# A change to a kernel

A Trainium2 kernel in Tile. Each change is traced through the code before it is run; then its result is given, and at the end why.

## The inputs

From the reference program:

~~~python
kernel_name = 'mk_xattn_ffn_d2_seqx_r8_b64c0d'
~~~

The reference program's inputs, by name, type and shape:

~~~text
x: float32 [16, 128, 256]
fside_S2_0: float32 [128]
ctx_2048: float32 [16, 128, 256]
L0_xattn_k: float32 [16, 256]
L0_ffn_W: float32 [256, 256]
L0_ffn_bias: float32 [256]
L0_ffn_rw1: float32 [64, 256]
L0_ffn_rb1: float32 [64]
L0_ffn_rw2: float32 [32, 64]
L0_ffn_rb2: float32 [32]
L0_ffn_A: float32 [16, 16, 256]
L0_ffn_B: float32 [16, 256, 16]
L0_ffn_gates: float32 [16]
L1_xattn_wq: float32 [256, 256]
L1_xattn_bq: float32 [256]
L1_xattn_wkv: float32 [512, 256]
L1_xattn_bkv: float32 [512]
L1_xattn_wp: float32 [256, 256]
L1_xattn_bp: float32 [256]
L1_ffn_router_w: float32 [32, 256]
L1_ffn_expert_bias: float32 [32]
L1_ffn_gate_w: float32 [32, 128, 256]
L1_ffn_up_w: float32 [32, 128, 256]
L1_ffn_down_w: float32 [32, 256, 128]
L1_ffn_shared_gate_w: float32 [128, 256]
L1_ffn_shared_up_w: float32 [128, 256]
L1_ffn_shared_down_w: float32 [256, 128]
~~~

## The kernel

This version passes the check below.

~~~python
from contextlib import ExitStack
import concourse.bass as bass
import concourse.tile as tile
from concourse import mybir
from concourse.masks import make_identity
from concourse._compat import with_exitstack
F32 = mybir.dt.float32
U32 = mybir.dt.uint32
I32 = mybir.dt.int32
ET = mybir.EngineType
AF = mybir.ActivationFunctionType
ALU = mybir.AluOpType
AX = mybir.AxisListType
P = 128
B = 16
S = 128
D = 256
NC2 = D // P
NH = 8
NF = S // NH
G = 4
NG = B // G
GT = G * S
E0, R0 = 16, 16
RH = 64
HEADS, DH = 16, 16
HW = 32
E1, TOPK, HID = 32, 4, 128
T = B * S
NDYN = T * TOPK // P - 1
NBLK = E1 + NDYN
RB = T // P
NRB = E1 * RB + 1
ZB = 4
XW = D + 2
NO_ROW = 2 * T * TOPK
EPS = 1e-5
ROUND = 12582912.0
RSQRT_BITS = float(0x5F3759DF)
@with_exitstack
def kernel_body(
    ctx: ExitStack,
    tc: tile.TileContext,
    x,
    ctxT,
    kpad,
    skip,
    rw1T,
    rb1,
    rw2T,
    rb2,
    gates,
    AT,
    WT,
    BT,
    bias0,
    wq,
    bq,
    wkvT,
    bk,
    bv,
    wp,
    bp,
    rwT,
    ebias,
    moe_w,
    out,
):
    nc = tc.nc
    V, A, PE, GP = nc.vector, nc.scalar, nc.tensor, nc.gpsimd
    keep = ctx.enter_context(tc.tile_pool(name="keep", bufs=1))
    psum = {}
    def open_psum(name, **banks):
        if psum:
            psum.pop("pool").__exit__(None, None, None)
        pool = tc.tile_pool(name=name, bufs=1, space=bass.MemoryType.PSUM, reuse_waits="tile")
        psum.update(pool=pool, tiles=pool.__enter__(), banks=banks)
    def bank(tag, name):
        return psum["tiles"].tile([P, 512], F32, tag=tag, name=name, bufs=psum["banks"][tag])
    def ps_a(name):
        return bank("a", name)
    def ps_b(name):
        return bank("b", name)
    def ps_c(name):
        return bank("c", name)
    open_psum("ps_conv", a=4, b=2, c=2)
    flip = [0]
    def evacuate(dst, src):
        flip[0] ^= 1
        if flip[0]:
            V.tensor_copy(dst, src)
        else:
            A.copy(dst, src)
    ident = keep.tile([P, P], F32, name="ident")
    make_identity(nc, ident)
    flipped = keep.tile([P, P], F32, name="flipped")
    GP.memset(flipped, 0.0)
    GP.affine_select(
        out=flipped, in_=flipped, compare_op=ALU.not_equal, fill=1.0,
        base=1 - P, pattern=[[1, P]], channel_multiplier=1,
    )
    minus_round = keep.tile([P, 1], F32, name="minus_round")
    GP.memset(minus_round, -ROUND)
    iota_u = keep.tile([P, E1], U32, name="iota_u")
    GP.iota(iota_u, pattern=[[1, E1]], base=0, channel_multiplier=0)
    iota_f = keep.tile([P, E1], F32, name="iota_f")
    V.tensor_copy(iota_f, iota_u)
    tri = keep.tile([P, P], F32, name="tri")
    GP.memset(tri, 1.0)
    GP.affine_select(
        out=tri, in_=tri, compare_op=ALU.is_gt, fill=0.0,
        base=0, pattern=[[1, P]], channel_multiplier=-1,
    )
    ones = keep.tile([P, P], F32, name="ones")
    GP.memset(ones, 1.0)
    upto = keep.tile([E1, 2, E1], F32, name="upto")
    GP.memset(upto, 1.0)
    GP.affine_select(
        out=upto[:, 0, :], in_=upto[:, 0, :], compare_op=ALU.is_ge, fill=0.0,
        base=0, pattern=[[1, E1]], channel_multiplier=-1,
    )
    V.tensor_copy(upto[:, 1, :], ident[:E1, :E1])
    row0 = keep.tile([P, E1], F32, name="row0")
    V.tensor_scalar(row0, iota_f, float(T), None, ALU.mult)
    full = keep.tile([P, RB - 1], F32, name="full")
    V.tensor_scalar(full, iota_f[:, 1:RB], float(P), None, ALU.mult)
    part_u = keep.tile([P, 1], U32, name="part_u")
    GP.iota(part_u, pattern=[[0, 1]], base=0, channel_multiplier=1)
    part_f = keep.tile([P, 1], F32, name="part_f")
    V.tensor_copy(part_f, part_u)
    def layernorm_stats(src, n, pool, name):
        mv = pool.tile([P, n, 2], F32, tag="ln_mv", name=f"mv_{name}")
        for j in range(n):
            st = pool.tile([P, 6], F32, tag="ln_st", name=f"st_{name}_{j}", bufs=4)
            V.bn_stats(st, src[:, j, :])
            V.bn_aggr(mv[:, j, :], st)
        hv = pool.tile([P, n], F32, tag="ln_hv", name=f"hv_{name}")
        V.tensor_scalar(hv, mv[:, :, 1], EPS, None, ALU.add)
        rs = pool.tile([P, n], F32, tag="ln_rs", name=f"rs_{name}")
        V.tensor_scalar(rs.bitcast(I32), hv.bitcast(I32), -0.5, RSQRT_BITS, ALU.mult, ALU.add)
        V.tensor_scalar(hv, hv, -0.5, None, ALU.mult)
        nb = pool.tile([P, n], F32, tag="ln_nb", name=f"nb_{name}")
        for _ in range(3):
            V.tensor_tensor(nb, rs, rs, ALU.mult)
            V.tensor_tensor(nb, nb, hv, ALU.mult)
            V.scalar_tensor_tensor(rs, nb, 1.5, rs, ALU.add, ALU.mult)
        V.scalar_tensor_tensor(nb, mv[:, :, 0], -1.0, rs, ALU.mult, ALU.mult)
        return rs, nb
    def normalize(dst, src, n, rs, nb):
        for j in range(n):
            A.activation(
                dst[:, j, :], src[:, j, :], AF.Identity, bias=nb[:, j : j + 1], scale=rs[:, j : j + 1]
            )
    def layernorm(dst, src, n, pool, name):
        rs, nb = layernorm_stats(src, n, pool, name)
        normalize(dst, src, n, rs, nb)
    def transpose_two(dst, src, j0, name, copy=None):
        pt = ps_b(f"pt_{name}_{j0}")
        ptv = pt.rearrange("p (j c s) -> p j c s", j=2, c=NC2)
        for j in range(2):
            for c in range(NC2):
                PE.transpose(ptv[:, j, c, :], src[:, j0 + j, c * P : (c + 1) * P], ident)
        (copy or evacuate)(dst[:, :, j0 : j0 + 2, :].rearrange("p c j s -> p j c s"), ptv)
    def transpose_pair(dst, src, name):
        for j0 in range(0, src.shape[1], 2):
            transpose_two(dst, src, j0, name)
    def quantize(dst, src, n, pool, name):
        am = pool.tile([P, n], F32, tag="q_am", name=f"am_{name}")
        V.tensor_reduce(am, src, AX.X, ALU.max, apply_absolute_value=True)
        sc = pool.tile([P, n], F32, tag="q_sc", name=f"sc_{name}")
        V.tensor_scalar(sc, am, 1.0 / 127.0, 1e-8, ALU.mult, ALU.max)
        rs = pool.tile([P, n], F32, tag="q_rs", name=f"rsc_{name}")
        V.reciprocal(rs, sc)
        for j in range(n):
            V.tensor_scalar(dst[:, j, :], src[:, j, :], rs[:, j : j + 1], ROUND, ALU.mult, ALU.add)
        return sc
    def unquantize(dst, n, sc):
        for j in range(n):
            V.tensor_scalar(
                dst[:, j, :], dst[:, j, :], ROUND, sc[:, j : j + 1], ALU.subtract, ALU.mult
            )
    xs_dram = tc.dram_tile([NRB * P, XW], F32, name="xs_dram")
    ys_dram = tc.dram_tile([T * TOPK, D], F32, name="ys_dram")
    x1 = [keep.tile([P, G, D], F32, name=f"x1_{g}") for g in range(NG)]
    rows_i = keep.tile([P, B, TOPK], I32, name="rows_i")
    hit = keep.tile([P, B, E1], F32, name="hit")
    before = keep.tile([P, B + 1, E1], F32, name="before")
    V.memset(before[:, 0, :], 0.0)
    result_u = keep.tile([P, B, TOPK], U32, name="result_u")
    GP.iota(result_u, pattern=[[P * TOPK, B], [1, TOPK]], base=0, channel_multiplier=TOPK)
    mid_pool = tc.tile_pool(name="mid", bufs=1)
    mid = mid_pool.__enter__()
    kTs = [mid.tile([P, NC2, 2, GT], F32, name=f"kT_{i}") for i in range(2)]
    vas = [mid.tile([P, G, HEADS, HW], F32, name=f"va_{i}") for i in range(2)]
    cT = mid.tile([P, NC2, B, S], F32, name="cT")
    cTf = cT.rearrange("p c b s -> p c (b s)")
    wkv_sb = mid.tile([P, NC2, 2 * D], F32, name="wkv_sb")
    bv_bc = mid.tile([P, D], F32, name="bv_bc")
    with tc.tile_pool(name="conv", bufs=1) as cp:
        xs = []
        for g in range(NG):
            t = cp.tile([P, G, D], F32, name=f"xs_{g}")
            nc.sync.dma_start(t, x[g * G : (g + 1) * G].rearrange("b s d -> s b d"))
            xs.append(t)
        HB = B // 2
        for hf in range(2):
            cols = slice(hf * HB * S, (hf + 1) * HB * S)
            A.dma_start(cTf[:, :, cols], ctxT[:, cols].rearrange("(c p) t -> p c t", p=P))
        tt = cp.tile([P, NF, D], F32, name="tt")
        row = kpad.shape[1]
        for f in range(0, NF, 2):
            tr = cp.tile([P, 2, D], F32, tag="tr", name=f"tr_{f}", bufs=3)
            nc.sync.dma_start(tr, bass.AP(kpad.tensor, f * row, [[1, P], [row, 2], [1, D]]))
            pt = ps_c(f"ptt_{f}")
            PE.matmul(pt, flipped, tr.rearrange("p f l -> p (f l)"), start=True, stop=True)
            evacuate(tt[:, f : f + 2, :].rearrange("p f l -> p (f l)"), pt)
        skip_bc = cp.tile([P, S], F32, name="skip_bc")
        A.dma_start(skip_bc, skip.partition_broadcast(P))
        def load(src, shape, name, pool=keep, eng=None):
            t = pool.tile(shape, F32, name=name)
            (eng or nc.sync).dma_start(t, src)
            return t
        chunked = "(c p) o -> p c o"
        nc.sync.dma_start(wkv_sb, wkvT.rearrange(chunked, p=P))
        bk_sb = load(bk, [P, NC2], "bk_sb")
        nc.sync.dma_start(bv_bc, bv.partition_broadcast(P))
        rw1_sb = load(rw1T.rearrange(chunked, p=P), [P, NC2, RH], "rw1_sb")
        rb1_sb = load(rb1, [RH, 1], "rb1_sb")
        rw2_sb = load(rw2T, [RH, E0], "rw2_sb")
        rb2_bc = load(rb2.partition_broadcast(P), [P, E0], "rb2_bc")
        gates_bc = load(gates.partition_broadcast(P), [P, E0], "gates_bc")
        at_sb = load(AT.rearrange(chunked, p=P), [P, NC2, E0 * R0], "at_sb")
        wt_sb = load(WT.rearrange(chunked, p=P), [P, NC2, D], "wt_sb")
        bt_sb = load(BT.rearrange(chunked, p=P), [P, NC2, D], "bt_sb")
        bias0_bc = load(bias0.partition_broadcast(P), [P, D], "bias0_bc")
        bq_sb = load(bq, [P, NC2], "bq_sb")
        bp_bc = load(bp.partition_broadcast(P), [P, D], "bp_bc")
        rw_sb = load(rwT.rearrange(chunked, p=P), [P, NC2, E1], "rw_sb")
        eb_bc = load(ebias.partition_broadcast(P), [P, E1], "eb_bc")
        rbg = keep.tile([P, E0], F32, name="rbg")
        GP.tensor_tensor(rbg, rb2_bc, gates_bc, ALU.add)
        odd = cp.tile([P, 1], U32, name="odd")
        V.tensor_scalar(odd, part_u, DH, None, ALU.bitwise_and)
        kq = keep.tile([P, 2], F32, name="kq")
        V.tensor_scalar(kq[:, 1:2], odd, 0.25 / DH, None, ALU.mult)
        V.tensor_scalar(kq[:, 0:1], kq[:, 1:2], -1.0, 0.25, ALU.mult, ALU.add)
        bkq = keep.tile([P, NC2, 2], F32, name="bkq")
        for i in range(2):
            V.tensor_scalar(bkq[:, :, i], bk_sb, kq[:, i : i + 1], None, ALU.mult)
        zero = cp.tile([P, 2 * XW], F32, name="zero")
        GP.memset(zero, 0.0)
        for e in range(E1):
            rows = xs_dram[e * T : e * T + ZB * P]
            nc.sync.dma_start(
                rows.rearrange("(m p n) d -> p m (n d)", p=P, n=2),
                zero.unsqueeze(1).to_broadcast([P, ZB // 2, 2 * XW]),
            )
        nc.sync.dma_start(xs_dram[E1 * T :], zero[:, :XW])
        vT = cp.tile([P, NC2, B, S], F32, name="vT")
        for g in range(NG):
            xn = cp.tile([P, G, D], F32, tag="xn1", name=f"xn1_{g}", bufs=2)
            layernorm(xn, xs[g], G, cp, f"a{g}")
            transpose_pair(vT[:, :, g * G : (g + 1) * G, :], xn, f"v{g}")
        oT = cp.tile([P, NC2, B, S], F32, name="oT")
        cube = [P, HB, NH, NH]
        for hf in range(2):
            bs = slice(hf * HB, (hf + 1) * HB)
            for f in range(NF):
                ch = slice(f * NH, (f + 1) * NH)
                kv = []
                for c in range(NC2):
                    t = cp.tile([P, 512], F32, tag=f"kv{c}", name=f"kv{c}_{hf}_{f}", bufs=3)
                    GP.tensor_tensor(
                        t.rearrange("p (b j i) -> p b j i", b=HB, j=NH),
                        vT[:, c, bs, ch].unsqueeze(2).to_broadcast(cube),
                        cT[:, c, bs, ch].unsqueeze(3).to_broadcast(cube),
                        ALU.mult,
                    )
                    kv.append(t)
                y = [ps_a(f"y{c}_{hf}_{f}") for c in range(NC2)]
                PE.matmul(y[0], tt[:, f, 0:P], kv[0], start=True, stop=True)
                PE.matmul(y[1], tt[:, f, P:D], kv[0], start=True, stop=False)
                PE.matmul(y[1], tt[:, f, 0:P], kv[1], start=False, stop=True)
                for c in range(NC2):
                    pr = cp.tile([P, 512], F32, tag="pr", name=f"pr{c}_{hf}_{f}", bufs=3)
                    prv = pr.rearrange("p (b j i) -> p b j i", b=HB, j=NH)
                    V.tensor_tensor(
                        prv,
                        y[c].rearrange("p (b j i) -> p b j i", b=HB, j=NH),
                        cT[:, c, bs, ch].unsqueeze(2).to_broadcast(cube),
                        ALU.mult,
                    )
                    V.tensor_reduce(oT[:, c, bs, ch], prv, AX.X, ALU.add)
            for c in range(NC2):
                flat = [P, HB, S]
                t1 = cp.tile(flat, F32, tag="sk1", name=f"sk1_{hf}_{c}", bufs=1)
                GP.tensor_tensor(t1, vT[:, c, bs, :], cT[:, c, bs, :], ALU.mult)
                GP.tensor_tensor(t1, t1, skip_bc.unsqueeze(1).to_broadcast(flat), ALU.mult)
                sk = cp.tile([P, HB * NF], F32, tag="sk", name=f"sk_{hf}_{c}", bufs=2)
                V.tensor_reduce(
                    sk, t1.rearrange("p b (f i) -> p (b f) i", i=NH), AX.X, ALU.add
                )
                t2 = cp.tile([P, HB * NF, NH], F32, tag="sk2", name=f"sk2_{hf}_{c}", bufs=1)
                GP.tensor_tensor(
                    t2,
                    cT[:, c, bs, :].rearrange("p b (f j) -> p (b f) j", j=NH),
                    sk.unsqueeze(2).to_broadcast([P, HB * NF, NH]),
                    ALU.mult,
                )
                ov = oT[:, c, bs, :].rearrange("p b (f j) -> p (b f) j", j=NH)
                GP.tensor_tensor(ov, ov, t2, ALU.add)
            for b0 in range(hf * HB, (hf + 1) * HB, 2):
                po = ps_b(f"po_{b0}")
                pov = po.rearrange("p (j c l) -> p j c l", j=2, c=NC2)
                for j in range(2):
                    for c in range(NC2):
                        PE.transpose(pov[:, j, c, :], oT[:, c, b0 + j, :], ident)
                g, j0 = divmod(b0, G)
                V.tensor_tensor(
                    x1[g][:, j0 : j0 + 2, :],
                    xs[g][:, j0 : j0 + 2, :],
                    po.rearrange("p (j d) -> p j d", j=2),
                    ALU.add,
                )
    sync_dep = mybir.DependencyInfo(mybir.DependencyClass.Sync, mybir.DependencyReason.DATA)
    scatters, results = [], []
    def apart(ins, group, done):
        tc.declare_no_dep(ins, group=group, reason="disjoint rows")
        tc.add_to_no_dep_group(group, ins)
        done.append(ins)
    def after(ins, done):
        for d in done:
            tc.add_manual_dep(ins, d.name, sync_dep, reason="rows of all")
    at_pool = tc.tile_pool(name="at", bufs=2, reuse_waits="tile")
    gw = at_pool.__enter__()
    rt_pool = tc.tile_pool(name="rt", bufs=2, side="right", reuse_waits="tile")
    rt = rt_pool.__enter__()
    for t in vas:
        GP.memset(t, 0.0)
        GP.memset(t[:, :, :, DH : DH + 1], 1.0)
    wsh = rt.tile([P, moe_w.shape[2]], F32, name="wsh", bufs=1)
    nc.sync.dma_start(wsh, moe_w[E1])
    acc = x1
    open_psum("ps_groups", s=3, b=2, v=1, c=2)
    def onehot(dst, idx, n, name):
        V.tensor_tensor(
            dst,
            iota_f[:, :n].unsqueeze(1).to_broadcast([P, G, n]),
            idx.unsqueeze(2).to_broadcast([P, G, n]),
            ALU.is_equal,
        )
    def top8(src, name, pool):
        n = src.shape[1]
        mx = pool.tile([P, n, 8], F32, tag="mx", name=f"mx_{name}")
        ix = pool.tile([P, n, 8], U32, tag="ix", name=f"ix_{name}")
        for j in range(n):
            V.max(mx[:, j, :], src[:, j, :])
            V.max_index(ix[:, j, :], mx[:, j, :], src[:, j, :])
        ixf = pool.tile([P, n, 8], F32, tag="ixf", name=f"ixf_{name}")
        V.tensor_copy(ixf, ix)
        return mx, ixf
    wdT = {nm: keep.tile([P, NC2, NC2, P], F32, name=f"{nm}_dT") for nm in ("wq", "wp")}
    wqdT, wpdT = [wdT[nm].rearrange("p c o s -> p c (o s)") for nm in ("wq", "wp")]
    def quantized_weights():
        for i, (nm, src) in enumerate((("wq", wq), ("wp", wp))):
            w = rt.tile([P, NC2, D], F32, tag=f"gu{i}", name=f"{nm}_sb", bufs=1)
            nc.sync.dma_start(w, src.rearrange("(c p) o -> p c o", p=P))
            wd = rt.tile([P, NC2, D], F32, tag="pick", name=f"{nm}_d", bufs=1)
            yield
            sc = quantize(wd, w, NC2, gw, nm)
            yield
            unquantize(wd, NC2, sc)
            yield
            yield
            transpose_pair(wdT[nm], wd, nm)
            yield
    def keys_values(t4):
        cols = slice(t4 * GT, (t4 + 1) * GT)
        for o in range(NC2):
            pk = ps_c(f"pk_{t4}_{o}")
            for c in range(NC2):
                PE.matmul(
                    pk, wkv_sb[:, c, o * P : (o + 1) * P], cTf[:, c, cols],
                    start=(c == 0), stop=(c == NC2 - 1),
                )
            V.tensor_scalar(
                kTs[t4 % 2][:, o, 0, :], pk, kq[:, 0:1], bkq[:, o, 0:1], ALU.mult, ALU.add
            )
            A.activation(
                kTs[t4 % 2][:, o, 1, :], pk, AF.Identity, bias=bkq[:, o, 1:2], scale=kq[:, 1:2]
            )
            yield
        for b in range(t4 * G, (t4 + 1) * G):
            pv = ps_c(f"pv_{b}")
            for c in range(NC2):
                PE.matmul(
                    pv[:, :D], cT[:, c, b, :], wkv_sb[:, c, D : 2 * D],
                    start=(c == 0), stop=(c == NC2 - 1),
                )
            V.tensor_tensor(
                vas[t4 % 2][:, b % G, :, 0:DH],
                pv[:, :D].rearrange("p (h d) -> p h d", d=DH),
                bv_bc.rearrange("p (h d) -> p h d", d=DH),
                ALU.add,
            )
            yield
    def prepare(g):
        xn = gw.tile([P, G, D], F32, tag="xn", name=f"xn2_{g}")
        rs, nb = layernorm_stats(x1[g], G, gw, f"b{g}")
        yield
        normalize(xn, x1[g], G, rs, nb)
        GP.tensor_tensor(x1[g], x1[g], bias0_bc.unsqueeze(1).to_broadcast([P, G, D]), ALU.add)
        yield
        xT = gw.tile([P, NC2, G, S], F32, tag="xT", name=f"xT2_{g}")
        yield
        for j0 in range(0, G, 2):
            transpose_two(xT, xn, j0, f"f{g}", A.copy)
            yield
        xTf = xT.rearrange("p c j s -> p c (j s)")
        ph = ps_c(f"ph_{g}")
        for c in range(NC2):
            PE.matmul(ph[:RH, :], rw1_sb[:, c, :], xTf[:, c, :], start=(c == 0), stop=(c == NC2 - 1))
        hT = gw.tile([RH, GT], F32, tag="hT", name=f"hT_{g}")
        A.activation(hT, ph[:RH, :], AF.Silu, bias=rb1_sb)
        yield
        yield
        pl = ps_c(f"pl_{g}")
        plv = pl[:, : G * E0].rearrange("p (j e) -> p j e", j=G)
        for j in range(G):
            PE.matmul(plv[:, j, :], hT[:, j * S : (j + 1) * S], rw2_sb, start=True, stop=True)
        small = [P, G, E0]
        lg = gw.tile(small, F32, tag="lg0", name=f"lg0_{g}")
        V.tensor_tensor(lg, plv, rbg.unsqueeze(1).to_broadcast(small), ALU.add)
        yield
        mx, ixf = top8(lg, f"r{g}", gw)
        yield
        df = gw.tile([P, G], F32, tag="df", name=f"df_{g}")
        V.tensor_tensor(df, mx[:, :, 1], mx[:, :, 0], ALU.subtract)
        e2 = gw.tile([P, G], F32, tag="e2", name=f"e2_{g}")
        A.activation(e2, df, AF.Exp)
        yield
        c1 = gw.tile([P, G], F32, tag="c1", name=f"c1_{g}")
        V.tensor_scalar(c1, e2, 1.0, None, ALU.add)
        V.reciprocal(c1, c1)
        c2 = gw.tile([P, G], F32, tag="c2", name=f"c2_{g}")
        V.tensor_tensor(c2, e2, c1, ALU.mult)
        co = gw.tile(small, F32, tag="co", name=f"co_{g}")
        oh = gw.tile(small, F32, tag="oh0", name=f"oh0_{g}")
        onehot(co, ixf[:, :, 0], E0, "co")
        V.tensor_tensor(co, co, c1.unsqueeze(2).to_broadcast(small), ALU.mult)
        onehot(oh, ixf[:, :, 1], E0, "oh")
        V.tensor_tensor(oh, oh, c2.unsqueeze(2).to_broadcast(small), ALU.mult)
        V.tensor_tensor(co, co, oh, ALU.add)
        wxs = {}
        for j0 in range(0, G, 2):
            pa = ps_c(f"pa_{g}_{j0}")
            pav = pa.rearrange("p (j e r) -> p j e r", j=2, e=E0)
            for j in range(2):
                for c in range(NC2):
                    PE.matmul(
                        pa[:, j * D : (j + 1) * D], xT[:, c, j0 + j, :], at_sb[:, c, :],
                        start=(c == 0), stop=(c == NC2 - 1),
                    )
            wx = gw.tile([P, 2, E0, R0], F32, tag="wx", name=f"wx_{g}_{j0}")
            V.tensor_tensor(
                wx, pav, co[:, j0 : j0 + 2, :].unsqueeze(3).to_broadcast([P, 2, E0, R0]), ALU.mult
            )
            wxs[j0] = wx
            yield
        yield
        for j0 in range(0, G, 2):
            wxT = gw.tile([P, NC2, 2, S], F32, tag="wxT", name=f"wxT_{g}_{j0}")
            transpose_two(wxT, wxs[j0].rearrange("p j e r -> p j (e r)"), 0, f"w{g}_{j0}", A.copy)
            yield
            pf = ps_c(f"pf_{g}_{j0}")
            for j in range(2):
                o = pf[:, j * D : (j + 1) * D]
                for c in range(NC2):
                    PE.matmul(o, xT[:, c, j0 + j, :], wt_sb[:, c, :], start=(c == 0), stop=False)
                for c in range(NC2):
                    PE.matmul(o, wxT[:, c, j, :], bt_sb[:, c, :], start=False, stop=(c == NC2 - 1))
            V.tensor_tensor(
                x1[g][:, j0 : j0 + 2, :], x1[g][:, j0 : j0 + 2, :],
                pf.rearrange("p (j d) -> p j d", j=2), ALU.add,
            )
            yield
        xn = gw.tile([P, G, D], F32, tag="xn", name=f"xn3_{g}")
        rs, nb = layernorm_stats(x1[g], G, gw, f"c{g}")
        yield
        normalize(xn, x1[g], G, rs, nb)
        GP.tensor_tensor(x1[g], x1[g], bp_bc.unsqueeze(1).to_broadcast([P, G, D]), ALU.add)
        yield
        yield
        sc = quantize(xn, xn, G, gw, f"x{g}")
        yield
        unquantize(xn, G, sc)
        yield
        yield
        xT = gw.tile([P, NC2, G, S], F32, tag="xT", name=f"xT3_{g}")
        for j0 in range(0, G, 2):
            transpose_two(xT, xn, j0, f"q{g}", A.copy)
            yield
        yield
        qT = gw.tile([P, NC2, GT], F32, tag="qT", name=f"qT_{g}", bufs=3)
        for o in range(NC2):
            pq = ps_c(f"pq_{g}_{o}")
            for c in range(NC2):
                PE.matmul(
                    pq, wqdT[:, c, o * P : (o + 1) * P], xT[:, c].rearrange("p j s -> p (j s)"),
                    start=(c == 0), stop=(c == NC2 - 1),
                )
            A.activation(qT[:, o, :], pq, AF.Identity, bias=bq_sb[:, o : o + 1])
        ready[g] = qT
        yield
    ready = {}
    def attention():
        n_steps = 4 * B
        exs, pts, eTs, pvs, ods, scs = {}, {}, {}, {}, {}, {}
        ss = {}
        for n in range(n_steps + 8):
            if n < n_steps:
                b, r = divmod(n, 4)
                g, j = divmod(b, G)
                if r % 2 == 0:
                    seq = slice(j * S, (j + 1) * S)
                    for i in range(2):
                        ss[n + i] = bank("s", f"s_{n + i}")
                    for c in range(NC2):
                        for i in range(2):
                            rows = slice((r + i) * HW, (r + i + 1) * HW)
                            PE.matmul(
                                ss[n + i][:, c * 2 * S : (c + 1) * 2 * S].rearrange("p (h m) -> p h m", h=2),
                                ready[g][rows, c, seq], kTs[g % 2][rows, c, :, seq],
                                start=True, stop=True, tile_position=((r + i) * HW, 0),
                            )
                sc = ss.pop(n)
                scv = sc.rearrange("p (a m) -> p a m", a=4)
                nm = gw.tile([P, 4], F32, tag="nm", name=f"nm_{n}", bufs=4)
                V.tensor_reduce(nm, scv, AX.X, ALU.max)
                ex = gw.tile([P, 4, S], F32, tag="ex", name=f"ex_{n}", bufs=4)
                V.tensor_tensor(
                    ex, scv, nm.unsqueeze(2).to_broadcast([P, 4, S]), ALU.subtract
                )
                A.activation(ex, ex, AF.Exp)
                exs[n] = ex
            m = n - 2
            if 0 <= m < n_steps:
                ex = exs.pop(m)
                pt = ps_b(f"pe_{m}")
                for a in range(4):
                    PE.transpose(pt[:, a * S : (a + 1) * S], ex[:, a, :], ident)
                eT = gw.tile([P, 4, S], F32, tag="eT", name=f"eT_{m}", bufs=3)
                A.copy(eT.rearrange("p a n -> p (a n)"), pt)
                eTs[m] = eT
            m = n - 3
            if 0 <= m < n_steps:
                b, r = divmod(m, 4)
                if r == 0:
                    pvs[b] = bank("v", f"pav_{b}")
                eT = eTs.pop(m)
                g, j = divmod(b, G)
                for a in range(4):
                    PE.matmul(
                        pvs[b][a * HW : (a + 1) * HW, r * S : (r + 1) * S],
                        vas[g % 2][:, j, a // 2 * NH + r * 2 + a % 2, :], eT[:, a, :], start=True, stop=True,
                        tile_position=(0, a * HW),
                    )
                if r == 3:
                    oh = gw.tile([P, 4, S], F32, tag="oh", name=f"oh_{b}", bufs=1)
                    A.copy(oh.rearrange("p r n -> p (r n)"), pvs.pop(b))
                    ods[b] = oh
            m = n - 4
            if 0 <= m < n_steps and m % 4 == 3:
                b = m // 4
                oh = ods.pop(b)
                po = ps_c(f"po_{b}")
                for r in range(4):
                    PE.transpose(po[:, r * S : (r + 1) * S], oh[:, r, :], ident)
                pov = po.rearrange("p (h d) -> p h d", d=HW)
                rd = gw.tile([P, HEADS], F32, tag="rd", name=f"rd_{b}")
                V.reciprocal(rd, pov[:, :, DH])
                ob = gw.tile([P, 1, D], F32, tag="ob", name=f"ob_{b}")
                V.tensor_tensor(
                    ob.rearrange("p one (h d) -> p (one h) d", d=DH), pov[:, :, 0:DH],
                    rd.unsqueeze(2).to_broadcast([P, HEADS, DH]), ALU.mult,
                )
                ods[b] = gw.tile([P, 1, D], F32, tag="od", name=f"od_{b}")
                scs[b] = quantize(ods[b], ob, 1, gw, f"o{b}")
            m = n - 6
            if 0 <= m < n_steps and m % 4 == 3:
                b = m // 4
                od = ods.pop(b)
                pt = ps_b(f"pot_{b}")
                for c in range(NC2):
                    PE.transpose(pt[:, c * P : (c + 1) * P], od[:, 0, c * P : (c + 1) * P], ident)
                oTb = gw.tile([P, NC2, S], F32, tag="oTb", name=f"oTb_{b}")
                A.activation(
                    oTb.rearrange("p c n -> p (c n)"), pt[:, :D], AF.Identity, bias=minus_round
                )
                ods[b] = oTb
            m = n - 7
            if 0 <= m < n_steps and m % 4 == 3:
                b = m // 4
                g, j = divmod(b, G)
                oTb = ods.pop(b)
                pp = ps_c(f"pp_{b}")
                for c in range(NC2):
                    PE.matmul(
                        pp[:, :D], oTb[:, c, :], wpdT[:, c, :], start=(c == 0), stop=(c == NC2 - 1)
                    )
                V.scalar_tensor_tensor(
                    acc[g][:, j, :], pp[:, :D], scs.pop(b), acc[g][:, j, :], ALU.mult, ALU.add
                )
            yield
    xT4s = {}
    def route(b0, n):
        g, j0 = divmod(b0, G)
        src = acc[g][:, j0 : j0 + n, :]
        m = 2 if b0 == B - 4 else G
        xe = rt.tile([P, m, TOPK, XW], F32, tag=f"xe{m}", name=f"xe_{b0}", bufs=1)[:, :n]
        rs, nb = layernorm_stats(src, n, rt, f"d{b0}")
        yield
        normalize(xe[:, :, 0, :D], src, n, rs, nb)
        yield
        for j in range(n):
            A.copy(xe[:, j, 1:, :D], xe[:, j, 0:1, :D].to_broadcast([P, TOPK - 1, D]))
        GP.tensor_copy(xe[:, :, :, D].bitcast(U32), result_u[:, b0 : b0 + n, :])
        yield
        if j0 == 0:
            xT4s[g] = rt.tile([P, NC2, G, S], F32, tag="xT4", name=f"xT4_{g}")
        xT4 = xT4s[g][:, :, j0 : j0 + n, :]
        for j in range(0, n, 2):
            transpose_two(xT4, xe[:, :, 0, :D], j, f"m{b0}", A.copy)
            yield
        yield
        pl = ps_c(f"pr_{b0}")
        plv = pl[:, : n * E1].rearrange("p (j e) -> p j e", j=n)
        for j in range(n):
            for c in range(NC2):
                PE.matmul(
                    plv[:, j, :], xT4[:, c, j, :], rw_sb[:, c, :],
                    start=(c == 0), stop=(c == NC2 - 1),
                )
        shape = [P, n, E1]
        def tmp(name):
            return rt.tile(shape, F32, tag=name, name=f"{name}_{b0}", bufs=1)
        z = tmp("z")
        yield
        V.tensor_copy(z, plv)
        yield
        e = tmp("e")
        A.activation(e, z, AF.Abs)
        A.activation(e, e, AF.Exp, scale=-1.0)
        yield
        u = tmp("u")
        V.tensor_scalar(u, e, 1.0, None, ALU.add)
        yield
        ln = tmp("ln")
        A.activation(ln, u, AF.Ln)
        V.tensor_scalar(u, u, 1.0, None, ALU.subtract)
        one = tmp("one")
        V.tensor_scalar(one, u, 0.0, None, ALU.is_equal)
        V.tensor_tensor(u, u, one, ALU.add)
        V.reciprocal(u, u)
        yield
        V.tensor_tensor(ln, ln, u, ALU.mult)
        V.tensor_tensor(ln, ln, one, ALU.add)
        V.tensor_tensor(ln, ln, e, ALU.mult)
        V.scalar_tensor_tensor(z, z, 0.0, ln, ALU.max, ALU.add)
        sco = tmp("sco")
        yield
        A.activation(sco, z, AF.Sqrt)
        yield
        bsc = tmp("bsc")
        V.tensor_tensor(bsc, sco, eb_bc.unsqueeze(1).to_broadcast(shape), ALU.add)
        _, ixf = top8(bsc, f"m{b0}", rt)
        yield
        four = [P, n, TOPK, E1]
        oh = rt.tile(four, F32, tag="oh4", name=f"oh4_{b0}", bufs=1)
        V.tensor_tensor(
            oh, iota_f.unsqueeze(1).unsqueeze(1).to_broadcast(four),
            ixf[:, :, :TOPK].unsqueeze(3).to_broadcast(four), ALU.is_equal,
        )
        tiles = slice(b0, b0 + n)
        V.tensor_reduce(hit[:, tiles, :], oh.rearrange("p j k e -> p j e k"), AX.X, ALU.add)
        for j in range(b0, b0 + n):
            V.tensor_tensor(before[:, j + 1, :], before[:, j, :], hit[:, j, :], ALU.add)
        yield
        pr = ps_c(f"prank_{b0}")
        prv = pr[:, : n * E1]
        PE.matmul(prv, tri, hit[:, tiles, :].rearrange("p j e -> p (j e)"), start=True, stop=False)
        PE.matmul(prv, ones, before[:, tiles, :].rearrange("p j e -> p (j e)"), start=False, stop=True)
        pick = rt.tile(four, F32, tag="pick", name=f"pick_{b0}", bufs=1)
        V.tensor_tensor(pick, oh, sco.unsqueeze(2).to_broadcast(four), ALU.mult)
        share = rt.tile([P, n, TOPK], F32, tag="share", name=f"share_{b0}")
        V.tensor_reduce(share, pick, AX.X, ALU.add)
        sm = rt.tile([P, n], F32, tag="sm", name=f"sm_{b0}")
        V.tensor_reduce(sm, share, AX.X, ALU.add)
        V.tensor_scalar(sm, sm, 1e-20, None, ALU.add)
        V.reciprocal(sm, sm)
        V.tensor_tensor(
            xe[:, :, :, D + 1], share, sm.unsqueeze(2).to_broadcast([P, n, TOPK]), ALU.mult
        )
        row = tmp("row")
        V.tensor_tensor(
            row, prv.rearrange("p (j e) -> p j e", j=n),
            row0.unsqueeze(1).to_broadcast(shape), ALU.add,
        )
        V.tensor_tensor(pick, oh, row.unsqueeze(2).to_broadcast(four), ALU.mult)
        rows_f = rt.tile([P, n, TOPK], F32, tag="rows_f", name=f"rows_f_{b0}")
        V.tensor_reduce(rows_f, pick, AX.X, ALU.add)
        V.tensor_copy(rows_i[:, tiles, :], rows_f)
        for j in range(n):
            for k in range(TOPK):
                d = GP.indirect_dma_start(
                    out=xs_dram, in_=xe[:, j, k, :], in_offset=None,
                    out_offset=bass.IndirectOffsetOnAxis(ap=rows_i[:, b0 + j, k : k + 1], axis=0),
                )
                apart(d.ins, "scatter", scatters)
        yield
    up0 = NC2 * 2 * HID
    def shared_expert(g):
        xT4 = xT4s.pop(g)
        wgu = wsh[:, :up0].rearrange("p (c w i) -> p c w i", c=NC2, w=2)
        xTf = xT4.rearrange("p c j s -> p c (j s)")
        gu = []
        for w in range(2):
            pgu = ps_c(f"pg{w}_{g}")
            for c in range(NC2):
                PE.matmul(pgu, wgu[:, c, w, :], xTf[:, c, :], start=(c == 0), stop=(c == NC2 - 1))
            t = rt.tile([P, GT], F32, tag=f"gu{w}", name=f"gus{w}_{g}", bufs=1)
            V.tensor_scalar(t, pgu, 7.0, -7.0, ALU.min, ALU.max)
            gu.append(t)
            yield
        gc, uc = gu
        A.activation(gc, gc, AF.Silu)
        V.tensor_tensor(uc, gc, uc, ALU.mult)
        yield
        for j0 in range(0, G, 2):
            pd = ps_c(f"pd_{g}_{j0}")
            for j in range(2):
                PE.matmul(
                    pd[:, j * D : (j + 1) * D],
                    uc[:, (j0 + j) * S : (j0 + j + 1) * S], wsh[:, up0 : up0 + D],
                    start=True, stop=True,
                )
            V.tensor_tensor(
                acc[g][:, j0 : j0 + 2, :], acc[g][:, j0 : j0 + 2, :],
                pd.rearrange("p (j d) -> p j d", j=2), ALU.add,
            )
            yield
    left = keep.tile([P, NBLK], F32, name="left")
    table = keep.tile([1, 2, P], I32, name="table")
    none = keep.tile([P, NBLK], I32, name="none")
    bits = keep.tile([P, NBLK], I32, name="bits")
    def block_table():
        pn = ps_c("pn")
        PE.matmul(pn[:E1, 0:1], before[:, B, :], ones[:, 0:1], start=True, stop=True)
        n = rt.tile([E1, 1], F32, name="n_e", bufs=1)
        yield
        V.tensor_copy(n, pn[:E1, 0:1])
        own = rt.tile([E1, E1], F32, name="own", bufs=1)
        V.tensor_scalar(own, ident[:E1, :E1], n, None, ALU.mult)
        pw = bank("v", "pw")
        PE.matmul(pw[:, :E1], ones[:E1, :], own, start=True, stop=True)
        yield
        V.tensor_copy(left[:, :E1], pw[:, :E1])
        over = rt.tile([E1, RB - 1], F32, name="over", bufs=1)
        V.tensor_scalar(over, full[:E1, :], n, None, ALU.is_lt)
        more = rt.tile([E1, 1], F32, name="more", bufs=1)
        V.tensor_reduce(more, over, AX.X, ALU.add)
        more_bc = rt.tile([E1, P], F32, name="more_bc", bufs=1)
        V.tensor_copy(more_bc, more.to_broadcast([E1, P]))
        pc = ps_c("pc")
        PE.matmul(pc[:, : 2 * E1], more_bc, upto.rearrange("p a e -> p (a e)"), start=True, stop=True)
        yield
        cm = rt.tile([P, 2, E1], F32, name="cm", bufs=1)
        V.tensor_copy(cm.rearrange("p a e -> p (a e)"), pc[:, : 2 * E1])
        past = rt.tile([P, E1], F32, name="past", bufs=1)
        V.tensor_scalar(past, cm[:, 0, :], part_f, None, ALU.is_le)
        er = rt.tile([P, 2], F32, name="er", bufs=1)
        V.tensor_reduce(er[:, 0:1], past, AX.X, ALU.add)
        V.tensor_tensor(past, past, cm[:, 1, :], ALU.mult)
        off = rt.tile([P, 1], F32, name="off", bufs=1)
        V.tensor_reduce(off, past, AX.X, ALU.add)
        V.scalar_tensor_tensor(off, off, -1.0, part_f, ALU.mult, ALU.add)
        V.tensor_scalar(off, off, 1.0, None, ALU.add)
        V.scalar_tensor_tensor(er[:, 1:2], er[:, 0:1], float(RB), off, ALU.mult, ALU.add)
        V.tensor_scalar(er[:, 1:2], er[:, 1:2], float(E1 * RB), None, ALU.min)
        of = rt.tile([P, E1], F32, name="of", bufs=1)
        V.tensor_scalar(of, iota_f, er[:, 0:1], None, ALU.is_equal)
        V.tensor_tensor(of, of, left[:, :E1], ALU.mult)
        rest = rt.tile([P, 1], F32, name="rest", bufs=1)
        V.tensor_reduce(rest, of, AX.X, ALU.add)
        V.scalar_tensor_tensor(rest, off, -float(P), rest, ALU.mult, ALU.add)
        more_own = rt.tile([NDYN, NDYN], F32, name="more_own", bufs=1)
        V.tensor_scalar(more_own, ident[:NDYN, :NDYN], rest[:NDYN, :], None, ALU.mult)
        PE.matmul(pw[:, E1:NBLK], ones[:NDYN, :], more_own, start=True, stop=True)
        yield
        V.tensor_copy(left[:, E1:NBLK], pw[:, E1:NBLK])
        V.tensor_scalar(er[:, 0:1], er[:, 0:1], float(E1 - 1), None, ALU.min)
        pe = ps_c("per")
        for i in range(2):
            PE.matmul(pe[0:1, i * P : (i + 1) * P], er[:, i : i + 1], ident, start=True, stop=True)
        yield
        V.tensor_copy(table.rearrange("p a q -> p (a q)"), pe[0:1, : 2 * P])
        free = rt.tile([P, NBLK], F32, name="free", bufs=1)
        V.tensor_scalar(free, left, part_f, None, ALU.is_le)
        V.tensor_scalar(none, free, float(NO_ROW), None, ALU.mult)
        V.tensor_scalar(bits, free, 1.0, None, ALU.subtract)
        yield
    xs_blocks = xs_dram.rearrange("(n p) d -> n p d", p=P)
    def load_rows(b, rb):
        xb = yp.tile([P, XW], F32, tag="xb", name=f"xb_{b}", bufs=14)
        ld = nc.sync.dma_start(xb, xs_blocks[rb].rearrange("n p d -> (n p) d"))
        after(ld.ins, scatters)
        return xb
    def turn(b, xb):
        pt = ps_b(f"xbt_{b}")
        for c in range(NC2):
            PE.transpose(pt[:, c * P : (c + 1) * P], xb[:, c * P : (c + 1) * P], ident)
        xbT = yp.tile([P, NC2, P], F32, tag="xbT", name=f"xbT_{b}", bufs=4)
        evacuate(xbT.rearrange("p c n -> p (c n)"), pt[:, :D])
        return xbT
    def hidden(b, xbT, w):
        pgu = ps_a(f"pgu_{b}")
        if b < E1:
            for i in range(2):
                for c in range(NC2):
                    PE.matmul(
                        pgu[:, i * P : (i + 1) * P], w((c * 2 + i) * HID, HID), xbT[:, c, :],
                        start=(c == 0), stop=(c == NC2 - 1),
                    )
        else:
            for c in range(NC2):
                PE.matmul(
                    pgu[:, : 2 * P], xbT[:, c, :], w(c * 2 * HID, 2 * HID),
                    start=(c == 0), stop=(c == NC2 - 1),
                )
        gu = yp.tile([P, 2, P], F32, tag="gu", name=f"gu_{b}", bufs=3)
        V.tensor_scalar(
            gu.rearrange("p w n -> p (w n)"), pgu[:, : 2 * P], 7.0, -7.0, ALU.min, ALU.max
        )
        A.activation(gu[:, 0, :], gu[:, 0, :], AF.Silu)
        hb = yp.tile([P, P], F32, tag="hb", name=f"hb_{b}", bufs=5)
        V.tensor_tensor(hb, gu[:, 0, :], gu[:, 1, :], ALU.mult)
        return hb
    def turn_hidden(b, hr):
        pt = ps_b(f"hbt_{b}")
        PE.transpose(pt[:, :P], hr, ident)
        hb = yp.tile([P, P], F32, tag="hbT", name=f"hbT_{b}", bufs=3)
        evacuate(hb, pt[:, :P])
        return hb
    def down(b, xb, hb, w):
        pd = ps_c(f"pdb_{b}")
        PE.matmul(pd[:, :D], hb, w(up0, D), start=True, stop=True)
        yb = yp.tile([P, D], F32, tag="yb", name=f"yb_{b}", bufs=16)
        A.activation(yb, pd[:, :D], AF.Copy, scale=xb[:, D + 1 : D + 2])
        ri = yp.tile([P, 1], I32, tag="ri", name=f"ri_{b}", bufs=16)
        V.tensor_scalar(
            ri, xb[:, D : D + 1].bitcast(I32), bits[:, b : b + 1], none[:, b : b + 1],
            ALU.bitwise_and, ALU.bitwise_or,
        )
        d = GP.indirect_dma_start(
            out=ys_dram, in_=yb, in_offset=None,
            out_offset=bass.IndirectOffsetOnAxis(ap=ri, axis=0),
            bounds_check=T * TOPK - 1, oob_is_err=False,
        )
        apart(d.ins, "results", results)
    def combine(g):
        for j in range(g * G, (g + 1) * G):
            yg = yp.tile([P, TOPK * D], F32, tag="yg", name=f"yg_{j}", bufs=6)
            eng = nc.sync if j % 2 else nc.scalar
            ld = eng.dma_start(
                yg, ys_dram[j * P * TOPK : (j + 1) * P * TOPK].rearrange("(p k) d -> p (k d)", p=P)
            )
            after(ld.ins, results)
            E = GP if j % 3 == 2 else V
            E.tensor_tensor(yg[:, : 2 * D], yg[:, : 2 * D], yg[:, 2 * D :], ALU.add)
            E.tensor_tensor(yg[:, :D], yg[:, :D], yg[:, D : 2 * D], ALU.add)
            E.tensor_tensor(acc[g][:, j % G, :], acc[g][:, j % G, :], yg[:, :D], ALU.add)
            if j % 2:
                nc.sync.dma_start(
                    out[j - 1 : j + 1].rearrange("b s d -> s b d"), acc[g][:, j % G - 1 : j % G + 1, :]
                )
    def chain(*stages):
        for stage in stages:
            yield from stage
    def turns(*stages):
        stages = list(stages)
        while stages:
            stages = [st for st in stages if next(st, stages) is not stages]
    def later(stage, n):
        for _ in range(n):
            yield
        yield from stage
    turns(prepare(0), later(prepare(1), 4), later(keys_values(0), 8), later(quantized_weights(), 8))
    attend = attention()
    behind = ahead = iter(())
    for g in range(NG):
        ahead = chain(
            ahead,
            keys_values(g + 1) if g + 1 < NG else (),
            prepare(g + 2) if g + 2 < NG else (),
        )
        for r in range(16):
            next(attend)
            if g and r == 7:
                behind = chain(behind, route((g - 1) * G, G), *([shared_expert(g - 1)] if g - 1 < 2 else []))
            for _ in range(2 if g + 1 < NG else 4):
                next(ahead, None)
                next(behind, None)
    turns(ahead)
    behind = chain(behind, route(B - 4, 2))
    turns(attend, behind, behind, behind)
    at_pool.__exit__(None, None, None)
    mid_pool.__exit__(None, None, None)
    wt_pool = ctx.enter_context(tc.tile_pool(name="wt", bufs=1, reuse_waits="tile"))
    wts = wt_pool.tile([P, E1, moe_w.shape[2]], F32, name="wts")
    EARLY = 12
    for e in range(EARLY):
        nc.sync.dma_start(wts[:, e, :], moe_w[e])
    turns(route(B - 2, 2))
    turns(block_table(), chain(shared_expert(NG - 2), shared_expert(NG - 1)))
    rt_pool.__exit__(None, None, None)
    open_psum("ps_blocks", a=4, b=2, c=2)
    yp = ctx.enter_context(tc.tile_pool(name="yp", bufs=1, reuse_waits="tile"))
    def own_weights(e):
        return lambda at, n: wts[:, e, at : at + n]
    def further_weights(q):
        e = nc.values_load(
            table[0:1, 0, q : q + 1], engines=[ET.PE], min_val=0, max_val=E1 - 1,
            skip_runtime_bounds_check_because="a count of experts",
        )
        return lambda at, n: wts[:, bass.ds(e, 1), at : at + n].rearrange("p o n -> p (o n)")
    def row_block(q):
        rb = nc.values_load(
            table[0:1, 1, q : q + 1], engines=[ET.SP], min_val=0, max_val=NRB - 1,
            skip_runtime_bounds_check_because="a block of the table",
        )
        return bass.ds(rb, 1)
    LEAD, TURN, LAG = 8, 2, 3
    xbs, xbTs, hbs, ws = {}, {}, {}, {}
    for i in range(-LEAD, NBLK + LAG):
        if 0 <= i < E1 - EARLY:
            A.dma_start(wts[:, EARLY + i, :], moe_w[EARLY + i])
        b = i + LEAD
        if b < NBLK:
            xbs[b] = load_rows(b, slice(b * RB, b * RB + 1) if b < E1 else row_block(b - E1))
        b = i + TURN
        if 0 <= b < NBLK:
            xbTs[b] = turn(b, xbs[b])
        if 0 <= i < NBLK:
            ws[i] = own_weights(i) if i < E1 else further_weights(i - E1)
            hbs[i] = hidden(i, xbTs.pop(i), ws[i])
        b = i - LAG + 1
        if E1 <= b < NBLK:
            hbs[b] = turn_hidden(b, hbs[b])
        b = i - LAG
        if 0 <= b < NBLK:
            down(b, xbs.pop(b), hbs.pop(b), ws.pop(b))
    for g in range(NG):
        combine(g)
    psum.pop("pool").__exit__(None, None, None)
def _inputs(i):
    import numpy as np
    def a(name):
        return np.asarray(i[name])
    k = a("L0_xattn_k")
    kpad = np.zeros((NF, P - 1 + D), k.dtype)
    kpad[:, P - 1 :] = k
    gu = np.stack([a("L1_ffn_gate_w"), a("L1_ffn_up_w")], 1)
    gus = np.stack([a("L1_ffn_shared_gate_w"), a("L1_ffn_shared_up_w")], 0)[None]
    gu = np.concatenate([gu, gus], 0)
    gu = gu.reshape(E1 + 1, 2, HID, NC2, P).transpose(0, 4, 3, 1, 2).reshape(E1 + 1, P, -1)
    dn = np.concatenate([a("L1_ffn_down_w"), a("L1_ffn_shared_down_w")[None]], 0)
    moe_w = np.concatenate([gu, dn.transpose(0, 2, 1)], 2)
    wkv, bkv = a("L1_xattn_wkv"), a("L1_xattn_bkv")
    def columns(v):
        return v.reshape(NC2, P).T
    return {
        "x": a("x"),
        "ctxT": a("ctx_2048").transpose(2, 0, 1).reshape(D, B * S),
        "kpad": kpad,
        "skip": a("fside_S2_0").reshape(1, S),
        "rw1T": a("L0_ffn_rw1").T,
        "rb1": a("L0_ffn_rb1").reshape(RH, 1),
        "rw2T": a("L0_ffn_rw2")[:E0].T,
        "rb2": a("L0_ffn_rb2")[:E0].reshape(1, E0),
        "gates": a("L0_ffn_gates").reshape(1, E0),
        "AT": a("L0_ffn_A").reshape(E0 * R0, D).T,
        "WT": a("L0_ffn_W").T,
        "BT": a("L0_ffn_B").transpose(0, 2, 1).reshape(E0 * R0, D),
        "bias0": a("L0_ffn_bias").reshape(1, D),
        "wq": a("L1_xattn_wq"),
        "bq": columns(a("L1_xattn_bq")),
        "wkvT": wkv.T,
        "bk": columns(bkv[:D]),
        "bv": bkv[D:].reshape(1, D),
        "wp": a("L1_xattn_wp").reshape(D, NC2, 4, 2, DH).transpose(0, 2, 1, 3, 4).reshape(D, D),
        "bp": a("L1_xattn_bp").reshape(1, D),
        "rwT": a("L1_ffn_router_w").T,
        "ebias": a("L1_ffn_expert_bias").reshape(1, E1),
        "moe_w": moe_w,
    }
def kernel(**inputs):
    import numpy as _np
    import concourse.bacc as _bacc
    import concourse.tile as _tile
    from concourse import mybir as _mybir
    from concourse.bass_utils import run_bass_kernel_spmd as _run
    nc = _bacc.Bacc("TRN2", target_bir_lowering=False, num_devices=1)
    arrays, args = {}, []
    for name, v in _inputs(inputs).items():
        v = _np.ascontiguousarray(v)
        arrays[f"in_{name}_dram"] = v
        args.append(
            nc.dram_tensor(f"in_{name}_dram", v.shape, _mybir.dt.from_np(v.dtype), kind="ExternalInput").ap()
        )
    args.append(nc.dram_tensor("out_0_dram", (B, S, D), F32, kind="ExternalOutput").ap())
    with _tile.TileContext(nc) as tc:
        kernel_body(tc, *args)
    r = _run(nc, [arrays], core_ids=[0])
    return r.results[0]["out_0_dram"]
~~~

## The check

Each version is built for the chip and then run in the instruction-level simulator with its race detector on. The run must end, and the outputs must be finite and agree with the reference within bounds. A version can fail by a data race, a semaphore race, a deadlock, NaN or inf, wrong values, a read of memory that it has not written, or a refusal by the build. The simulator fills memory that was never written with NaN and refuses most reads of bytes that still belong to an earlier tile. Tile gives a tile its slot at its first write; tiles of one tag take their slots in the order in which the code first writes them, while other ready work may be reordered; a deadlock over slots is found when the kernel is built.

## Change 1, to the kernel above

~~~diff
--- before.py
+++ after.py
@@ -1,4 +1,4 @@
-from contextlib import ExitStack
+from contextlib import ExitStack, nullcontext
 import concourse.bass as bass
 import concourse.tile as tile
 from concourse import mybir
@@ -536,7 +536,9 @@
                 sc = ss.pop(n)
                 scv = sc.rearrange("p (a m) -> p a m", a=4)
                 nm = gw.tile([P, 4], F32, tag="nm", name=f"nm_{n}", bufs=4)
-                V.tensor_reduce(nm, scv, AX.X, ALU.max)
+                mx = V.tensor_reduce(nm, scv, AX.X, ALU.max)
+                for _ in range(1 if n < n_steps - 16 else 2):
+                    pace(mx.ins)
                 ex = gw.tile([P, 4, S], F32, tag="ex", name=f"ex_{n}", bufs=4)
                 V.tensor_tensor(
                     ex, scv, nm.unsqueeze(2).to_broadcast([P, 4, S]), ALU.subtract
@@ -613,6 +615,18 @@
                 )
             yield
     xT4s = {}
+    waiting = []
+    def scatter():
+        xe, b, j, k = waiting.pop(0)
+        d = GP.indirect_dma_start(
+            out=xs_dram, in_=xe[:, j, k, :], in_offset=None,
+            out_offset=bass.IndirectOffsetOnAxis(ap=rows_i[:, b, k : k + 1], axis=0),
+        )
+        apart(d.ins, "scatter", scatters)
+        return d.ins
+    def pace(ins):
+        if waiting:
+            tc.add_manual_dep(scatter(), ins.name, sync_dep, reason="one by one")
     def route(b0, n):
         g, j0 = divmod(b0, G)
         src = acc[g][:, j0 : j0 + n, :]
@@ -710,13 +724,10 @@
         rows_f = rt.tile([P, n, TOPK], F32, tag="rows_f", name=f"rows_f_{b0}")
         V.tensor_reduce(rows_f, pick, AX.X, ALU.add)
         V.tensor_copy(rows_i[:, tiles, :], rows_f)
-        for j in range(n):
-            for k in range(TOPK):
-                d = GP.indirect_dma_start(
-                    out=xs_dram, in_=xe[:, j, k, :], in_offset=None,
-                    out_offset=bass.IndirectOffsetOnAxis(ap=rows_i[:, b0 + j, k : k + 1], axis=0),
-                )
-                apart(d.ins, "scatter", scatters)
+        waiting.extend((xe, b0 + j, j, k) for j in range(n) for k in range(TOPK))
+        if g + 1 == NG:
+            while waiting:
+                scatter()
         yield
     up0 = NC2 * 2 * HID
     def shared_expert(g):
@@ -896,6 +907,7 @@
         yield from stage
     turns(prepare(0), later(prepare(1), 4), later(keys_values(0), 8), later(quantized_weights(), 8))
     attend = attention()
+    HURRY = 0
     behind = ahead = iter(())
     for g in range(NG):
         ahead = chain(
@@ -904,7 +916,8 @@
             prepare(g + 2) if g + 2 < NG else (),
         )
         for r in range(16):
-            next(attend)
+            with tc.high_priority(HURRY) if g + 1 == NG else nullcontext():
+                next(attend)
             if g and r == 7:
                 behind = chain(behind, route((g - 1) * G, G), *([shared_expert(g - 1)] if g - 1 < 2 else []))
             for _ in range(2 if g + 1 < NG else 4):
@@ -912,7 +925,13 @@
                 next(behind, None)
     turns(ahead)
     behind = chain(behind, route(B - 4, 2))
-    turns(attend, behind, behind, behind)
+    def hurried():
+        while True:
+            with tc.high_priority(HURRY):
+                if next(attend, turns) is turns:
+                    return
+            yield
+    turns(hurried(), behind, behind, behind)
     at_pool.__exit__(None, None, None)
     mid_pool.__exit__(None, None, None)
     wt_pool = ctx.enter_context(tc.tile_pool(name="wt", bufs=1, reuse_waits="tile"))
@@ -943,7 +962,7 @@
     xbs, xbTs, hbs, ws = {}, {}, {}, {}
     for i in range(-LEAD, NBLK + LAG):
         if 0 <= i < E1 - EARLY:
-            A.dma_start(wts[:, EARLY + i, :], moe_w[EARLY + i])
+            tc.keep_in_program_order(A.dma_start(wts[:, EARLY + i, :], moe_w[EARLY + i]))
         b = i + LEAD
         if b < NBLK:
             xbs[b] = load_rows(b, slice(b * RB, b * RB + 1) if b < E1 else row_block(b - E1))
~~~

### Trace

1. The diff, hunk by hunk.
- Import: adds `nullcontext`.
- `attention`: keeps the `tensor_reduce` into `nm_{n}` as `mx` and calls `pace(mx.ins)` once for n < 48, twice for n = 48..63. Touches tags `nm`, `ex` and PSUM tag `s` through a new edge.
- New `waiting`, `scatter`, `pace`: one indirect DMA reads `xe[:, j, k, :]` and `rows_i[:, b, k]`, writes `xs_dram`, and gets a manual Sync edge.
- `route`: the scatters are queued in `waiting`, and flushed only if `g + 1 == NG`. Touches tags `xe4` and `xe2`, both `bufs=1`.
- `HURRY = 0`, and `tc.high_priority` around `next(attend)` for g = 3.
- `hurried()` wraps the tail of `attend` likewise.
- `tc.keep_in_program_order` around the late `wts` loads on ScalarE.

2. Direction of the new edge. `after` calls `tc.add_manual_dep(ins, d.name, ...)` so that a load waits for the scatters, so the first argument is the one that waits. In `pace`, `tc.add_manual_dep(scatter(), ins.name, sync_dep, ...)` therefore makes the scatter wait for the max of step n. `pace` and `waiting` are defined before the first `next(attend)`. For n = 0..30 the list is empty, as step 3 shows, and `if waiting` skips.

3. When does `route(0, 4)` fill `waiting`? Its yields, in order: statistics 1, `normalize` 2, copies 3, two transposes 4 and 5, bare 6, router matmuls 7, `z` 8, Exp 9, `u` 10, reciprocal 11, `sco` 12, Sqrt 13, `top8` 14, `before` 15, final 16. The first write of `xe` is in call 2, the first `ps_b` tile in call 4, and `waiting.extend` in call 16.
The route joins `behind` at g = 1, r = 7 (n = 23), with two calls per r. Calls 15 and 16 fall at r = 14, after attention step n = 30. The 16 entries are taken one per step from n = 31, so the last, (b = 3, k = 3), is tied to the max of n = 46.

4. When does `route(4, 4)` start? `shared_expert(0)` has 2 + 1 + 2 = 5 yields and ends by g = 2, r = 1. At g = 2, r = 7 (n = 39), calls 1 and 2 run, and `normalize(xe[:, :, 0, :D], ...)` writes `xe_4`. The tile comes from `rt.tile([P, m, TOPK, XW], F32, tag=f"xe{m}", ..., bufs=1)` with m = G = 4, the tag of `xe_0`. Steps 31..39 have taken 9 entries. The 7 left, tied to n = 40..46, still read `xe_0`. The single slot passes to `xe_4` only when all readers of `xe_0` are done, so the write of `xe_4` waits for max 46.

5. Can max 46 run without `xe_4`? Ready work may be reordered, so a late slot alone is not fatal; the test here is whether max 46 stands behind the write of `xe_4` by data, a slot count or the order of first writes within a tag.
At r = 8, step n = 40 writes `pe_38` on tag `b`. Then calls 3 and 4 of the route trace `transpose_two(xT4, xe[:, :, 0, :D], 0, "m4", A.copy)`, whose tile `pt_m4_0` is also `ps_b` and whose first write reads `xe_4`. Step n = 41 writes `pe_39 = ps_b(...)` after it. Tiles of one tag are first written in code order, so `pe_39` and every later `pe` stand behind `pt_m4_0`.

6. How far does attention get with `pe_39` held?
- `ex` has `bufs=4`. `ex_38` is freed by the transposes into `pe_38`, which lets `ex_42` in. The four slots then hold `ex_39..ex_42`, each freed only by `PE.transpose(pt[...], ex[:, a, :], ident)` into `pe_39..pe_42`. `ex_43` gets no slot.
- Tag `s` has 3 banks (`s=3`). `s_n` is read by the max and by `V.tensor_tensor(ex, scv, nm..., ALU.subtract)`. The subtracts up to n = 42 can run, so `s_43`, `s_44` and `s_45` can take the three banks. None is freed, because subtract 43 needs `ex_43`, and `ex_44` and `ex_45` come after it in the tag.
- `nm` has `bufs=4`: `nm_43..nm_46` need `nm_39..nm_42` freed, which those subtracts do. `nm` does not block.
At best, maxes 40..45 run and release six of the seven scatters. Max 46 reads `s_46`, which has no bank.

7. The margin is one step, so the count is checked again. `next(attend)` comes before the calls on `behind` in each r, so n = 30 finds the list empty. `n_steps - 16` = 48, so steps 31..46 pace once each: 46 − 31 + 1 = 16 entries. The sixteenth belongs to n = 46.
The cycle: write of `xe_4` → release of `xe_0` → scatter (3, 3) → max 46 → bank for `s_46` → subtract 43 → slot for `ex_43` → transposes into `pe_39` → first write of `pt_m4_0` → write of `xe_4`. Each link is a data edge, the manual edge, a slot count or tag order. None depends on timing or priority.

8. The next handover, `xe_4` to `xe_8`. `route(4, 4)` fills `waiting` after n = 46. Step 47 takes 1, steps 48..54 take 14, and step 55 takes the sixteenth. `route(8, 4)` begins after step 55 (g = 3, r = 7), so every reader of `xe_4` is traced before `xe_8` is written. The doubling at n = 48 covers this handover only.

9. The tail. `route(8, 4)` runs four calls per r and fills after n = 58. Steps 59..63 take 10, and 6 remain. `route(12, 2)` has m = 2, tag `xe2`, and g = 3, so `while waiting: scatter()` drains those 6 and its own 8. `route(14, 2)` returns to `xe4` after that flush and drains its own 8. The total is 16 + 16 + 16 + 8 + 8 = 64 = B × TOPK, all appended to `scatters` before the first `after(ld.ins, scatters)` in `load_rows`.

10. Indices and writers. The queued `b0 + j` and `j` match the removed loop. `V.tensor_copy(rows_i[:, tiles, :], rows_f)` and the write of `xe[:, :, :, D + 1]` are traced before `waiting.extend`, so each scatter reads written bytes. The scatter is still issued by GpSimd from an SBUF source.

11. `hurried()` returns when `next(attend, turns) is turns` and otherwise yields once per step, so the interleaving with `behind` is unchanged. The bodies of `high_priority` and `keep_in_program_order` are not printed. The `wts` loads keep their operands, and the finding does not rest on either call.

12. Weighing. The cycle of step 7 holds on every schedule, and a deadlock over slots is found when the kernel is built, before any simulated access. No race, unwritten read or wrong index turned up elsewhere. A refusal of one of the new calls is possible but not supported by the printed lines. The forecast is a deadlock on the single `xe4` slot between `xe_0` and `xe_4`.

Verdict before the run: it deadlocks (chance of passing: 7 in 100).

### Result

The version deadlocked.

~~~text
DeadlockException: Deadlock detected!
Tile xe_4_3142 (needed by I-3205, InstTensorCopy from kernel.py::641) is waiting for a slot of tag 'xe4' of pool 'rt' (bufs=1); all of that tag's slots are held by xe_0_2382.
Tile ex_43_3290 (needed by I-3291, InstTensorTensor from kernel.py::543) is waiting for a slot of tag 'ex' of pool 'at' (bufs=4); all of that tag's slots are held by ex_39_3110, ex_40_3187, ex_41_3218, ex_42_3254.
Tile s_46_3403 (needed by I-3405, InstMatmult from kernel.py::531) is waiting for a slot of tag 's' of pool 'ps_groups' (bufs=3); all of that tag's slots are held by s_43_3244, s_44_3327, s_45_3328.
If the tiles on a line above must be live at the same time, raise bufs= for their tag or give some of them another tag.
  line 1040, in kernel: with _tile.TileContext(nc) as tc:
~~~

## Trying a fix

Steps 6 and 7 found this: `xe_4` waits for `xe_0`, `ex_43` for `ex_39` to `ex_42`, and `s_46` for `s_43` to `s_45`. The one-per-step branch of `pace` sets it off. Two per step tie the last reader of `xe_0` to max 38, without a second slot.

~~~diff
--- before.py
+++ after.py
@@ -538,5 +538,5 @@
                 nm = gw.tile([P, 4], F32, tag="nm", name=f"nm_{n}", bufs=4)
                 mx = V.tensor_reduce(nm, scv, AX.X, ALU.max)
-                for _ in range(1 if n < n_steps - 16 else 2):
+                for _ in range(2):
                     pace(mx.ins)
                 ex = gw.tile([P, 4, S], F32, tag="ex", name=f"ex_{n}", bufs=4)
~~~

The first 16 entries go to steps 31 to 38, before `route(4, 4)` starts after step 39. The next 16 go to steps 47 to 54, before `route(8, 4)` after step 55. The tail keeps its 10 paced entries and its flush. Every manual edge then points to a max traced before the next `xe4` tile, and no tile grows. The remaining risk is a fault in the priority or program-order calls that the deadlock hid. Chance of passing: 88 in 100.

The patched version passed the check.

The pass confirms that two entries per step release `xe_0` before `xe_4` needs the slot, and that the deadlock hid no fault that the check sees; the patched version was not run on a chip. The patch cures the fault and keeps the manual edges. It gives up the one-by-one spacing before step 48: two scatters now share each max. The new calls passed too, though no run tested them alone.

## Why change 1 failed

The deciding rule is Tile's: tiles of one tag are first written in code order, and a slot passes on only after all readers of its earlier tile finish. A manual edge that makes such a reader wait on a later step of another stream can therefore close a cycle. In the original kernel the scatters had no edge to the later steps of `attention`, so one `xe4` slot sufficed.

On a chip. The build stops while the instructions are being ordered, so no program exists and nothing reaches a chip.

The trace in hindsight. Steps 6 and 7 decided the cycle, and they hold. Step 2 inferred the edge's direction from `after`; the deadlock bears it out. Step 5's link through `pt_m4_0` and `pe_39` follows from the code and is not named in the message. Step 4 named `normalize` as the write that takes the slot, while the message names an InstTensorCopy at line 641. Counted from the diff's hunk headers, that line is the `GP.tensor_copy` from `result_u` in call 3. It reads nothing that the route computes, so it can be ready before `normalize`. The cycle is the same, because `normalize`, whose result the transposes read, needs the same slot. Step 11 left the unprinted bodies of `high_priority` and `keep_in_program_order` open; the patched version keeps both calls, `high_priority` still with 0, so neither is refused there. The trace named no second fault, and the run showed none.

To carry over. When a change defers the readers of a tile whose slot a later tile needs, and ties them by an edge to later steps of another stream, find the step that releases the last reader. Then check whether that step is reachable within the stream's slot counts while the tag's next tile, and every shared-tag tile written behind it, is held.
